# A change to a kernel

A Trainium2 kernel in raw Bass. Each change is traced through the code before it is run; then its result is given, and at the end why.

## The inputs

From the reference program:

~~~python
kernel_name = 'mk_adaln_d2_jaxref_r8_3ce3ea'
~~~

The reference program's inputs, by name, type and shape:

~~~text
L0_attn_x: float32 [16, 256, 128]
L0_attn_Wq: float32 [128, 128]
L0_attn_bq: float32 [128]
L0_attn_Wk: float32 [128, 128]
L0_attn_bk: float32 [128]
L0_attn_Wv: float32 [128, 128]
L0_attn_bv: float32 [128]
L0_attn_Wpos: float32 [128, 128]
L0_attn_Wout: float32 [128, 128]
L0_attn_bout: float32 [128]
L0_attn_u_bias: float32 [16, 8]
L0_attn_v_bias: float32 [16, 8]
L0_attn_ln_gamma: float32 [128]
L0_attn_ln_beta: float32 [128]
L0_ffn_router_w: float32 [8, 128]
L0_ffn_w_gate: float32 [8, 256, 128]
L0_ffn_w_up: float32 [8, 256, 128]
L0_ffn_w_down: float32 [8, 128, 256]
L0_c: float32 [16, 128]
L0_wmod: float32 [128, 768]
L1_attn_wq: float32 [128, 128]
L1_attn_bq: float32 [128]
L1_attn_wk: float32 [128, 128]
L1_attn_bk: float32 [128]
L1_attn_wv: float32 [128, 128]
L1_attn_bv: float32 [128]
L1_attn_wo: float32 [128, 128]
L1_attn_bo: float32 [128]
L1_ffn_w_gate: float32 [352, 128]
L1_ffn_w_up: float32 [352, 128]
L1_ffn_w_down: float32 [128, 352]
L1_c: float32 [16, 128]
L1_wmod: float32 [128, 768]
~~~

## The kernel

This version passes the check below. Parts that the changes do not touch are left out, as marked.

~~~python
from contextlib import ExitStack
import numpy as np
import concourse.bass as bass
from concourse import mybir
F32 = mybir.dt.float32
F16 = mybir.dt.float16
I32 = mybir.dt.int32
ALU = mybir.AluOpType
ACT = mybir.ActivationFunctionType
AX_X = mybir.AxisListType.X
B, T, D = 16, 256, 128
H, DH = 16, 8
N = B * T
NT = N // 128
PAIRS = NT // 2
IL = 128 // B
HID, E = 256, 8
FF = 352
NPOS = 2 * T - 1
ND = D + H
SCALE = float(DH) ** -0.5
# ... lines 22 to 24 left out
VW = DH + 1
BANKS = (0, 4, 1, 5, 2, 6, 3, 7)
NAT_K, NAT_QV, NAT_QU = 0, 2, 4
def shape_constants():
    c = np.zeros((128, C_TOT), np.float32)
    pos = np.arange(T, dtype=np.float32)[:, None]
    div = np.exp(np.arange(0, D, 2, dtype=np.float32) * np.float32(-np.log(10000.0) / D))
    ang = (pos * div).astype(np.float32)
    near = np.stack([np.sin(ang), np.cos(ang)], -1).reshape(T, D)
    far = np.stack([np.sin(-ang), np.cos(-ang)], -1).reshape(T, D)
    c[:, C_POS:C_POS + NPOS] = np.concatenate([near[::-1], far[1:]], 0).T
    r = np.arange(128)
    c[:, C_BD:C_BD + 128] = (r[:, None] // DH == r[None, :] // DH)
    c[:, C_ID:C_ID + 128] = np.eye(128)
    return c
class Chain:
    def __init__(self, eng, sem):
        self.eng, self.sem, self.n, self.base = eng, sem, 0, 0
    def __call__(self, ins):
        self.n += 1
        ins.then_inc(self.sem, 1)
        self.eng.wait_ge(self.sem, self.base + self.n)
# ... lines 47 to 57 stand in the diff
    def sb(name, shape, dt, ctx):
        return ctx.enter_context(nc.sbuf_tensor(name, shape, dt))
    def sem(name):
        return outer.enter_context(nc.semaphore(name))
    with outer:
        R1 = sb("R1", [128, N], F32, outer)
        R2 = sb("R2", [128, NT, D], F32, outer)
        CON = sb("CON", [128, C_TOT], F32, outer)
        MOD = [sb(f"MOD{l}", [128, 6, D], F32, outer) for l in range(2)]
        LNS = sb("LNS", [128, D], F32, outer)
# ... lines 68 to 76 left out
        R1_bi = R1[:, :].rearrange("p (i b) -> p b i", b=B)
        NUM = R1[:, :].rearrange("p (b q s a) -> p q s a b", q=8, s=4, a=8)
        at = ExitStack()
        REG = sb("REG", [128, 12288], F32, at)
# ... lines 81 to 85 left out
        NQB = sb("NQB", [128, N], F16, at)
        PT = sb("PT", [128, 2, 512], F16, at)
        XP = [sb(f"XP{j}", [128, N], F16, at) for j in range(2)]
        XC = [sb(f"XC{j}", [128, N], F16, at) for j in range(2)]
        YP = [sb(f"YP{j}", [128, N], F16, at) for j in range(2)]
        YC = [sb(f"YC{j}", [128, N], F16, at) for j in range(2)]
        KC = [sb(f"KC{j}", [128, 4, T], F16, at) for j in range(2)]
        TB = [sb(f"TB{j}", [128, 320], F16, at) for j in range(2)]
        TM = [sb(f"TM{j}", [128, 288], F16, at) for j in range(2)]
        KM = [sb(f"KM{j}", [128, T], F16, at) for j in range(2)]
        V = sb("V", [128, B * 2 * H * VW + 32], F32, at)
        MX = [sb(f"MX{j}", [128, 32], F32, at) for j in range(2)]
        NEG = [sb(f"NEG{j}", [128, 16], F16, at) for j in range(2)]
# ... lines 99 to 102 left out
        NAT = [REG[:, 2048 * j:2048 * j + 2048].bitcast(F16) for j in range(6)]
        OB = [REG[:, 1024 + 512 * j:1024 + 512 * j + 512] for j in range(2)]
        TMP = [REG[:, 512 * j:512 * j + 512] for j in range(2)]
        VB = V[:, 0:B * 2 * H * VW].rearrange("p (b j h e) -> p b j h e", b=B, j=2, e=VW)
# ... lines 107 to 112 left out
        WGN = sb("WGN", [128, 16, 128], F32, mo)
        WUN = sb("WUN", [128, 16, 128], F32, mo)
        WDN = sb("WDN", [128, 16, 128], F32, mo)
# ... lines 116 to 118 left out
        W2 = [sb(f"W2{j}", [128, 2, 16, 128], F16, mo) for j in range(3)]
        XH = sb("XH", [128, 2, N], F16, mo)
        RN = sb("RN", [E, 128], F32, mo)
        RT = sb("RT", [128, E], F32, mo)
        RT2 = sb("RT2", [128, 2, E], F16, mo)
# ... lines 124 to 129 left out
        HH = [sb(f"HH{j}", [128, 2, 512], F16, mo) for j in range(4)]
# ... lines 131 to 140 left out
        QT = sb("QT", [128, N], F32, l1)
        KN = sb("KN", [128, B, 2, 128], F32, l1)
        VN = sb("VN", [128, B, 2, 130], F32, l1)
        EX = [sb(f"EX{j}", [128, 512], F32, l1) for j in range(2)]
        RL = [sb(f"RL{j}", [128, 512], F32, l1) for j in range(2)]
        KVM = sb("KVM", [128, B, ND], F32, l1)
# ... lines 147 to 154 left out
        FN = sb("FN", [128, 6 * 128 + FF], F32, ff)
        WGU = sb("WGU", [128, 2, FF], F32, ff)
        WD1 = sb("WD1", [128, 3, 128], F32, ff)
        SGP = sb("SGP", [128, 2, FF], F32, ff)
        HQ = [sb(f"HQ{j}", [128, 2, FF], F32, ff) for j in range(2)]
        XT = [sb(f"XT{j}", [128, 2, 128], F32, ff) for j in range(2)]
        HT = sb("HT", [128, 2, 3, 128], F32, ff)
        pair_buffers = [[QS[j][:, 2 * FF * v:2 * FF * (v + 1)].rearrange("p (k s) -> p k s", s=16) for j in range(2)]
                        + [AM[j][:, 2 * FF // 16 * v:2 * FF // 16 * (v + 1)] for j in range(3)] for v in range(2)]
        gate_up = PS[:, 0:4, 0:FF].rearrange("p (u w) f -> p u w f", w=2)
# ... lines 165 to 171 stand in the diff
        pe_prep, prep_done = sem("pe_prep"), sem("prep_done")
        h_ready, t_done, t_evac = sem("h_ready"), sem("t_done"), sem("t_evac")
        var_ready, rstd_ready = sem("var_ready"), sem("rstd_ready")
        proj, high_done, stage, v_mm, v_done = (sem(s) for s in ("proj", "high_done", "stage", "v_mm", "v_done"))
        zeroed = sem("zeroed")
        x_in = [sem(f"x_in{p}") for p in range(2)]
        y_in = [sem(f"y_in{p}") for p in range(2)]
        max_mm, max_done, neg_ready = (sem(s) for s in ("max_mm", "max_done", "neg_ready"))
        neg_in = [sem(f"neg_in{i}") for i in range(2)]
        st_mm, exp_done, pv_mm, ev_done = (sem(s) for s in ("st_mm", "exp_done", "pv_mm", "ev_done"))
        den_out, den_in, rec_ready, rec_out, rec_in, norm_done, num_out = (sem(s) for s in (
            "den_out", "den_in", "rec_ready", "rec_out", "rec_in", "norm_done", "num_out"))
        o_in, o_mm, o_add = sem("o_in"), sem("o_mm"), sem("o_add")
        ld_moe, ld_l1, ld_ff = (sem(s) for s in ("ld_moe", "ld_l1", "ld_ff"))
        m_tr, m_ev, lg_mm, cmb = sem("m_tr"), sem("m_ev"), sem("lg_mm"), sem("cmb")
        gu_mm, sg_done, h_done, y_mm, acc_done = (sem(s) for s in ("gu_mm", "sg_done", "h_done", "y_mm", "acc_done"))
        l_q, l_ex, l_qd, l_kv, l_kvd, l_kk, l_kkd = (sem(s) for s in (
            "l_q", "l_ex", "l_qd", "l_kv", "l_kvd", "l_kk", "l_kkd"))
        l_nd, l_ndd, l_o, l_od = (sem(s) for s in ("l_nd", "l_ndd", "l_o", "l_od"))
        f_w, f_tr, f_ev, f_gu, f_sg, f_h, f_ht, f_hv, f_y, f_out = (sem(s) for s in (
            "f_w", "f_tr", "f_ev", "f_gu", "f_sg", "f_h", "f_ht", "f_hv", "f_y", "f_out"))
        stored = sem("stored")
        block = outer.enter_context(nc.Block())
        x_tok = a["L0_attn_x"].rearrange("b (n l) d -> l b n d", l=IL)
# ... lines 196 to 202 stand in the diff
            for l in range(2):
                sp.dma_start(CTR[0:16, l, :], a[f"L{l}_c"]).then_inc(ld_c, 16)
                sp.dma_start(WMOD[l], a[f"L{l}_wmod"]).then_inc(ld_c, 16)
            for l in range(IL):
                sp.dma_start(R2[B * l:B * (l + 1), :, :], x_tok[l]).then_inc(ld_x, 16)
            for i, w in enumerate(("Wq", "Wk", "Wv", "Wpos", "Wout")):
                sp.dma_start(WN[:, i, :], a["L0_attn_" + w]).then_inc(ld_w, 16)
            for i, v in enumerate(("bq", "bk", "u_bias", "v_bias", "ln_gamma", "ln_beta")):
                src = a["L0_attn_" + v]
                src = src.rearrange("(p o) -> p o", o=1) if len(src.shape) == 1 else \
                    src.rearrange("h (d o) -> (h d) o", o=1)
# ... lines 214 to 279 stand in the diff
            sp.dma_start(WDN[:, :, :].rearrange("p (e c) k -> p e (c k)", e=E),
                         a["L0_ffn_w_down"].rearrange("e d k -> d e k")).then_inc(ld_moe, 16)
            sp.dma_start(RN[:, :], a["L0_ffn_router_w"]).then_inc(ld_moe, 16)
            sp.wait_ge(acc_done, 2 + 8 * E)
            for i, w in enumerate(("wq", "wk", "wv", "wo")):
                sp.dma_start(L1W[:, i, :], a["L1_attn_" + w]).then_inc(ld_l1, 16)
            sp.dma_start(BQ1[:, :], a["L1_attn_bq"].rearrange("(p o) -> p o", o=1)).then_inc(ld_l1, 16)
            sp.dma_start(BKV[:, 0:128], a["L1_attn_bk"].partition_broadcast(128)).then_inc(ld_l1, 16)
            sp.dma_start(BKV[:, 128:256], a["L1_attn_bv"].partition_broadcast(128)).then_inc(ld_l1, 16)
            sp.dma_start(BO1[:, :], a["L1_attn_bo"].partition_broadcast(128)).then_inc(ld_l1, 16)
            sp.wait_ge(l_od, 8)
            sp.wait_ge(zeroed, 14)
            for k, w in enumerate(("gate", "up")):
                src = a["L1_ffn_w_" + w]
                at0 = 384 * k
                sp.dma_start(FN[:, at0:at0 + 256].rearrange("p (c d) -> p c d", c=2),
                             src[0:256, :].rearrange("(c p) d -> p c d", p=128)).then_inc(ld_ff, 16)
                sp.dma_start(FN[0:96, at0 + 256:at0 + 384], src[256:FF, :]).then_inc(ld_ff, 16)
            sp.dma_start(FN[:, 768:768 + FF], a["L1_ffn_w_down"]).then_inc(ld_ff, 16)
            with sp.Fori(0, NT // 4) as c:
                sp.wait_ge(f_out, 2 * c + 3)
                for l in range(IL):
                    sp.dma_start(out_tok[l][:, bass.ds(4 * c, 4), :],
                                 R2[B * l:B * (l + 1), bass.ds(4 * c, 4), :]).then_inc(stored, 16)
            sp.wait_ge(stored, 16 * IL * (NT // 4))
        @block.gpsimd
        def _(gp):
            for t in (*YP, *YC, *XP, *XC):
                gp.memset(t[:, :].bitcast(F32), 0.0).then_inc(zeroed, 1)
            for t in TM:
                gp.memset(t[:, :].bitcast(F32), 0.0).then_inc(zeroed, 1)
            gp.memset(LN[:, 5, :], -0.5).then_inc(zeroed, 1)
            gp.wait_ge(zeroed, 11)
            for t in KC:
                gp.memset(t[96:97, :, :], 1.0).then_inc(zeroed, 1)
            gp.wait_ge(zeroed, 13)
            def inverse_root(n):
                for half in range(2):
                    tiles = slice(NT // 2 * half, NT // 2 * (half + 1))
                    gp.wait_ge(var_ready, 2 * n - 1 + half)
                    gp.tensor_tensor(LN[:, 2, tiles], LN[:, 1, tiles], LN[:, 5, tiles], ALU.pow).then_inc(root_done, 1)
                    gp.wait_ge(root_done, 2 * n - 1 + half)
                    gp.tensor_tensor(LN[:, 3, tiles], LN[:, 0, tiles], LN[:, 2, tiles], ALU.mult).then_inc(rstd_ready, 1)
            def shifted(order, dst, shift, ready):
                for c in range(8):
                    gp.wait_ge(scale_done, 8 * order + c + 1)
                    t = dst[:, 4 * c:4 * c + 4, :]
                    gp.tensor_tensor(t, t, shift.unsqueeze(1).to_broadcast([128, 4, D]), ALU.add).then_inc(ready, 1)
            def residual_bias(bias, gate, x, done):
                gp.tensor_tensor(bias, bias, gate, ALU.mult).then_inc(bias_done, 1)
                gp.wait_ge(bias_done, done)
# ... lines 331 to 333 left out
                last.then_inc(bias_done, 1)
                gp.wait_ge(bias_done, done + 1)
            def residual(products, x, tmp, done):
                for c in range(8):
                    gp.wait_ge(products, c + 1)
                    gp.tensor_tensor(R2[:, 4 * c:4 * c + 4, :], tmp[c % 2].rearrange("p (n d) -> p n d", n=4),
                                     x[:, 4 * c:4 * c + 4, :], ALU.add).then_inc(done, 1)
            gp.memset(V[:, :], 1.0).then_inc(ones_set, 1)
            inverse_root(1)
            gp.wait_ge(mod_ready, 1)
            shifted(0, HN, MOD[0][:, 0, :], pre_ready)
# ... lines 345 to 350 stand in the diff
                gp.wait_ge(den_out, 16 * (h + 1))
                gp.dma_start(RC[h % 2][:, :], den_d[h % 2].rearrange("(p x) -> p x", p=128)).then_inc(den_in, 16)
            def normalise(h):
                p = h % 2
                gp.wait_ge(rec_ready, h + 1)
                gp.dma_start(rec_d[p].rearrange("(p x) -> p x", p=128), RC[p][:, :]).then_inc(rec_out, 16)
                gp.wait_ge(rec_out, 16 * (h + 1))
                for g in range(4):
                    gp.dma_start(RB[p][32 * g:32 * g + 32, :],
                                 rec_d[p, 1024 * g:1024 * g + 1024].partition_broadcast(32)).then_inc(rec_in, 16)
# ... lines 361 to 363 left out
                for g in range(4):
                    gp.dma_start(R1[DH * h:DH * h + DH, :].rearrange("p (c g x) -> p c g x", c=4, g=4)[:, :, g],
                                 EV[p][32 * g:32 * g + DH, :].rearrange("p (c x) -> p c x", c=4)).then_inc(num_out, 16)
            for h in range(H):
# ... lines 368 to 370 left out
            normalise(H - 1)
            residual(o_mul, R2, TMP, o_add)
# ... lines 373 to 376 left out
            for c in range(LOW_POOL):
                gp.wait_ge(m_ev, c + 1)
                w, k4 = c // 4, slice(4 * (c % 4), 4 * (c % 4) + 4)
                gp.tensor_tensor(W2[w][:, 1, k4, :], (WGT, WUT, WDT)[w][:, k4, :], W2[w][:, 0, k4, :],
                                 ALU.subtract).then_inc(w_low, 1)
            gp.wait_ge(m_ev, 13)
            gp.tensor_tensor(RT2[:, 1, :], RT[:, :], RT2[:, 0, :], ALU.subtract).then_inc(w_low, 1)
# ... lines 384 to 389 left out
            residual(l_mul, R2, [CT[j][:, :] for j in range(2)], l_od)
            gp.wait_ge(l_od, 8)
            gp.memset(FN[:, :], 0.0).then_inc(zeroed, 1)
# ... lines 393 to 395 left out
            def stationary(m, v):
                gp.tensor_copy(XT[v][:, :, :], R1[:, bass.ds(256 * m, 256)].rearrange("p (u t) -> p u t", u=2)).then_inc(f_xt, 1)
            def scale_hidden(m, v):
                gp.wait_ge(f_round, m + 1)
# ... lines 400 to 414 left out
        def _(act):
# ... lines 416 to 419 left out
            def centre(k, src, dst, done, before=0):
                for n in range(NT):
                    if n % (NT // 2) == 0:
                        act.wait_ge(rstd_ready, 2 * k - 1 + n // (NT // 2))
                    last = A(dst[:, n, :], src[:, n, :], ACT.Identity, bias=LN[:, 3, n:n + 1], scale=LN[:, 2, n:n + 1])
                    if n % 4 == 3:
                        last.then_inc(done, 1)
            act.wait_ge(ld_x, 128)
            centre(1, R2, HN, centred)
            centre(2, HN, HN, h_ready)
            act.wait_ge(ld_col, 128)
            for c in range(8):
                act.wait_ge(t_done, c + 1)
                A(R1[:, 512 * c:512 * c + 512], banks[4 + c % 2][:, :], ACT.Identity,
                  bias=COL[:, 5:6], scale=COL[:, 4:5]).then_inc(t_evac, 1)
            for c in range(24):
                kind, chunk, bank = projection(c)
                act.wait_ge(proj, c + 1)
                if kind == 1:
                    A(NQB[:, :].rearrange("p (b i) -> p b i", b=B)[:, :, 32 * chunk:32 * chunk + 32],
                      bank.rearrange("p (i b) -> p b i", b=B), ACT.Identity, bias=VEC3[:, 1:2])
                A(NAT[2 * kind][:, 512 * chunk:512 * chunk + 512], bank, ACT.Identity,
                  bias=VEC3[:, kind:kind + 1]).then_inc(high_done, 1)
            def shift_row(n, half):
# ... lines 444 to 462 stand in the diff
                    act.wait_ge(o_mm, c - 1)
                A(OB[c % 2].rearrange("p (q a b) -> p q a b", q=4, a=8), NUM[:, c % 2::2, c // 2], ACT.Copy).then_inc(o_in, 1)
            centre(3, R2, HN1, centred)
            for c in range(12):
                act.wait_ge(m_tr, c + 1)
                w, k4 = c // 4, slice(4 * (c % 4), 4 * (c % 4) + 4)
                t = banks[c % 2][:, :].rearrange("p (w i) -> p w i", w=4)
                A(W2[w][:, 0, k4, :], t, ACT.Copy, scale=WS)
                A((WGT, WUT, WDT)[w][:, k4, :], t, ACT.Copy, scale=WS).then_inc(m_ev, 1)
# ... lines 472 to 474 left out
            for c in range(8):
                act.wait_ge(t_done, 8 + c + 1)
                cols = slice(512 * c, 512 * c + 512)
                A(XH[:, 0, cols], banks[4 + c % 2][:, :], ACT.Copy)
                A(R1[:, cols], banks[4 + c % 2][:, :], ACT.Copy).then_inc(t_evac, 1)
            act.wait_ge(gap_ready, 1)
            A(M1[2][:, :, :], M1[2][:, :, :], ACT.Exp).then_inc(cmb, 1)
            def high_hidden(tc, k):
                act.wait_ge(hb_done, 16 * tc + k + 3)
                act.wait_ge(y_mm, 8 * tc + k // 2 + 1)
                A(HH[k % 4][:, 0, :], HB[k % 2][:, :], ACT.Copy).then_inc(hi_done, 1)
            with act.Fori(0, 8) as tc:
                for k in range(16):
                    act.wait_ge(gu_mm, 16 * tc + k + 1)
                    act.wait_ge(hb_done, 16 * tc + k + 1)
# ... lines 490 to 493 left out
            centre(4, R2, HN2, centred)
            for c in range(8):
                act.wait_ge(t_done, 16 + c + 1)
                A(R1[:, 512 * c:512 * c + 512], banks[4 + c % 2][:, :], ACT.Copy).then_inc(t_evac, 1)
# ... lines 498 to 509 left out
            for c in range(8):
                act.wait_ge(l_tr, c + 1)
                A(R1_bi[:, 2 * c:2 * c + 2, :], banks[6 + c % 2].rearrange("p (b i) -> p b i", b=2), ACT.Copy).then_inc(l_ev, 1)
            centre(5, R2, HN3, centred)
            def evacuate_x(chunks):
                for c in chunks:
                    act.wait_ge(t_done, 24 + c + 1)
                    A(R1[:, 512 * c:512 * c + 512], banks[4 + c % 2][:, :], ACT.Copy).then_inc(t_evac, 1)
# ... lines 518 to 538 left out
        def _(pe):
# ... lines 540 to 545 left out
            pe.wait_ge(prep_done, 1)
# ... lines 547 to 554 left out
            pe.wait_ge(prep_done, 3)
            mm(banks[7][:, 0:NPOS], WPT[:, :], CON[:, C_POS:C_POS + NPOS], start=True, stop=True).then_inc(pe_prep, 1)
            def transposes(k, src, chunks=range(8)):
                for c in chunks:
                    pe.wait_ge(h_ready, 8 * k + c + 1)
                    if c >= 2:
                        pe.wait_ge(t_evac, 8 * k + c - 1)
                    for j in range(4):
                        last = tr(banks[4 + c % 2][:, 128 * j:128 * j + 128], src[:, 4 * c + j, :], ident)
                    last.then_inc(t_done, 1)
            transposes(0, HN)
            pe.wait_ge(t_evac, 8)
            for c in range(24):
                kind, chunk, bank = projection(c)
# ... lines 569 to 575 stand in the diff
                if c >= 2:
                    pe.wait_ge(v_done, c - 1)
                for j in range(4):
                    b, jt = 2 * c + j // 2, j % 2
                    last = mm(banks[6 + c % 2][:, 128 * j:128 * j + 128],
                              R1_bi[:, b, 128 * jt:128 * jt + 128], WVT[:, :], start=True, stop=True)
                last.then_inc(v_mm, 1)
            pe.wait_ge(stage, 24)
            pe.wait_ge(v_done, 8)
            def maximum_scores(h, kk):
                p, n = h % 2, 16 * h + kk
                if kk == 0:
                    pe.wait_ge(y_in[p], Y_LOADS * (h // 2 + 1))
                if n >= 2:
                    pe.wait_ge(max_done, n - 1)
                yp = YP[p][:, :].rearrange("p (m a) -> p a m", a=32)
                yc = YC[p][:, :].rearrange("p (m a) -> p a m", a=32)
                for half in range(2):
                    a = 2 * kk + half
                    o = banks[4 + kk % 2][:, T * half:T * half + T]
                    mm(o, yp[:, a], TM[p][:, 31 - a:31 - a + T], start=True, stop=False)
                    last = mm(o, yc[:, a], KM[p][:, :], start=False, stop=True)
                last.then_inc(max_mm, 1)
            def scores(h, k):
# ... lines 600 to 606 stand in the diff
                if k % 2 == 0 and g >= 2:
                    pe.wait_ge(exp_done, g - 1)
                o = ST[g % 2][:, k % 2, :]
                o_pos = o.rearrange("p (b s a) -> p a s b", s=4, a=8)
                xp = XP[p][:, :].rearrange("p (s a b) -> p a s b", s=4, b=B)
                for a in range(8):
                    y0 = 128 * jt - (8 * bank + a) + 63
                    mm(o_pos[:, a], TB[p][0:96, y0:y0 + 128], xp[0:96, 8 * bank + a], start=(a == 0), stop=False,
                       skip_group_check=True)
                xc = XC[p][:, :].rearrange("p (b s k a) -> p k b s a", s=4, k=8, a=8)
                for c in range(4):
                    last = mm(o[:, 128 * c:128 * c + 128].rearrange("p (b s a) -> p b s a", b=4, s=4),
                              KC[p][0:97, c, 128 * jt:128 * jt + 128], xc[0:97, bank, 4 * c:4 * c + 4],
                              start=False, stop=(c == 3), skip_group_check=True)
                if k % 2:
                    last.then_inc(st_mm, 1)
            def context_part(h, jt, half):
# ... lines 624 to 627 left out
                p = P[jt].rearrange("p (q b x) -> p b q x", q=8, b=B)
                for b in range(8 * half, 8 * half + 8):
                    c, g = b // 4, b % 4
                    v0 = ((b * 2 + jt) * H + h) * VW
                    last = mm(PV[32 * g:32 * g + 32, c, :].rearrange("p (q x) -> p q x", q=8), V[:, v0:v0 + 32], p[:, b],
                              start=(jt == 0 and c % 2 == 0), stop=(jt == 1), skip_group_check=True)
                if half:
                    last.then_inc(pv_mm, 1)
            for kk in range(16):
                maximum_scores(0, kk)
# ... lines 638 to 645 stand in the diff
                    if k in (11, 14):
                        context_part(h, 0, int(k == 14))
            context_part(H - 1, 1, 0)
            context_part(H - 1, 1, 1)
            for c in range(8):
                pe.wait_ge(o_in, c + 1)
                if c >= 2:
                    pe.wait_ge(o_mul, c - 1)
                for j in range(4):
                    last = mm(banks[2 + c % 2][:, 128 * j:128 * j + 128], OB[c % 2][:, 128 * j:128 * j + 128], WOT[:, :],
# ... lines 656 to 658 left out
            for c in range(12):
                if c >= 2:
                    pe.wait_ge(m_ev, c - 1)
                src = (WGN, WUN, WDN)[c // 4]
                for j in range(4):
                    last = tr(banks[c % 2][:, 128 * j:128 * j + 128], src[:, 4 * (c % 4) + j, :], ident)
# ... lines 665 to 669 left out
            pe.wait_ge(w_low, LOW_POOL + 1)
            pe.wait_ge(w_low_dve, 12 - LOW_POOL)
            pe.wait_ge(x_high, 8)
            for n in range(NT):
                cols = slice(128 * n, 128 * n + 128)
                o = banks[6][:, 2 * E * n:2 * E * n + 2 * E]
                mm(o, XH[:, 0, cols], RT2[:, :, :], start=(n == 0), stop=False, skip_group_check=True)
                last = mm(o[:, 0:E], XH[:, 1, cols], RT2[:, 0, :], start=False, stop=True, skip_group_check=True)
# ... lines 678 to 682 left out
            def experts_up(tc, k):
                pe.wait_ge(hb_done, 16 * tc + k + 1)
                x = [XH[:, s, bass.ds(512 * tc, 512)] for s in range(2)]
# ... lines 686 to 698 left out
            def experts(tc, first):
                for k in range(16):
                    experts_up(tc, k)
                    if k % 2 == 0:
                        if k >= 4:
                            expert_down(tc, k // 2 - 2)
                        elif not first:
# ... lines 706 to 714 left out
            for c in range(8):
                if c >= 2:
                    pe.wait_ge(l_qd, c - 1)
                mm(banks[c % 2], L1W[:, 0, :], R1[:, 512 * c:512 * c + 512], start=True, stop=True).then_inc(l_q, 1)
            for b in range(B):
                if b >= 2:
                    pe.wait_ge(l_kvd, 2 * (b - 1))
                for jt in range(2):
                    last = mm(banks[2 + b % 2][:, 256 * jt:256 * jt + 256], R1_bi[:, b, 128 * jt:128 * jt + 128],
                              L1W[:, 1:3, :], start=True, stop=True)
                last.then_inc(l_kv, 1)
            for b in range(B):
# ... lines 727 to 735 left out
            q_bi = QT[:, :].rearrange("p (i b) -> p b i", b=B)
            def turn_attention(c):
                pe.wait_ge(l_ndd, c + 1)
                if c >= 2:
                    pe.wait_ge(l_ev, c - 1)
                for j in range(4):
                    last = tr(banks[6 + c % 2][:, 128 * j:128 * j + 128], CT[c % 2][:, 128 * j:128 * j + 128], ident)
                last.then_inc(l_tr, 1)
# ... lines 744 to 756 left out
            pe.wait_ge(l_ev, 8)
            for c in range(8):
                if c >= 2:
                    pe.wait_ge(l_mul, c - 1)
                for j in range(4):
                    n = 4 * c + j
                    last = mm(banks[4 + c % 2][:, 128 * j:128 * j + 128], R1[:, 128 * n:128 * n + 128], L1W[:, 3, :],
# ... lines 764 to 813 left out
        def _(ve):
            TT, TS, STT = nc.vector.tensor_tensor, nc.vector.tensor_scalar, nc.vector.scalar_tensor_tensor
            step = Chain(ve, dve)
            ve.sem_inc(hb_done, 2)
            ve.sem_inc(acc_done, 2)
            def statistics(src, half):
                tiles = slice(NT // 2 * half, NT // 2 * (half + 1))
                for n in range(tiles.start, tiles.stop):
                    last = nc.vector.bn_stats(STAT[:, n, :], src[:, n, :])
# ... lines 823 to 832 left out
            def scaled(order, dst, scale):
                for c in range(8):
                    ve.wait_ge(centred, 8 * order + c + 1)
                    t = dst[:, 4 * c:4 * c + 4, :]
                    TT(t, t, scale.unsqueeze(1).to_broadcast([128, 4, D]), ALU.mult).then_inc(scale_done, 1)
# ... lines 838 to 844 left out
            last.then_inc(prep_done, 1)
# ... lines 846 to 861 left out
            nc.vector.tensor_copy(VEC3[:, 0:1], COL[:, 1:2]).then_inc(prep_done, 1)
            ve.sem_inc(mod_ready, 1)
# ... lines 864 to 873 left out
            ve.sem_inc(prep_done, 1)
            ve.wait_ge(pe_prep, 4)
            step(nc.vector.tensor_copy(PT[:, 0, 0:NPOS], banks[7][:, 0:NPOS]))
            step(TT(PT[:, 1, 0:NPOS], banks[7][:, 0:NPOS], PT[:, 0, 0:NPOS], ALU.subtract))
            ve.sem_inc(prep_done, 1)
            for c in range(24):
                kind, chunk, bank = projection(c)
                cols = slice(512 * chunk, 512 * chunk + 512)
                ve.wait_ge(high_done, c + 1)
                STT(NAT[2 * kind + 1][:, cols], bank, VEC3[:, kind:kind + 1], NAT[2 * kind][:, cols],
                    ALU.add, ALU.subtract).then_inc(stage, 1)
            ve.wait_ge(ones_set, 1)
            for c in range(8):
                ve.wait_ge(v_mm, c + 1)
                TT(VB[:, 2 * c:2 * c + 2, :, :, 0:DH], banks[6 + c % 2].rearrange("p (b j h e) -> p b j h e", b=2, j=2, e=DH),
                   BVR[:, :].rearrange("p (h e) -> p h e", e=DH).unsqueeze(1).unsqueeze(1).to_broadcast([128, 2, 2, H, DH]),
                   ALU.add).then_inc(v_done, 1)
            def maximum(h, kk):
                ve.wait_ge(max_mm, 16 * h + kk + 1)
                nc.vector.tensor_reduce(MX[h % 2][:, 2 * kk:2 * kk + 2],
                                        banks[4 + kk % 2].rearrange("p (a j) -> p a j", a=2), AX_X, ALU.max)\
                    .then_inc(max_done, 1)
            def negate(h, half):
                ve.wait_ge(max_done, 16 * h + 8 * half + 8)
                if h:
                    ve.wait_ge(neg_in[half], 16 * h)
                TS(NEG[half][:, :], MX[h % 2][:, 16 * half:16 * half + 16], -1.0, None, ALU.mult).then_inc(neg_ready, 1)
            def evacuate_context(h):
# ... lines 902 to 907 stand in the diff
                nc.vector.reciprocal(RC[h % 2][:, :], RC[h % 2][:, :]).then_inc(rec_ready, 1)
            for kk in range(16):
                maximum(0, kk)
                if kk % 8 == 7:
                    negate(0, kk // 8)
            for h in range(H):
                if h + 1 < H:
                    for kk in range(16):
                        maximum(h + 1, kk)
                        if kk % 8 == 7:
                            negate(h + 1, kk // 8)
                        if kk == 3 and h >= 2:
                            inverse_sums(h - 2)
                        if kk == 9 and h:
# ... lines 922 to 925 left out
            inverse_sums(H - 2)
            evacuate_context(H - 1)
            inverse_sums(H - 1)
# ... lines 929 to 933 left out
            for c in range(8):
                ve.wait_ge(o_mm, c + 1)
                gate_projection(c, banks[2 + c % 2], MOD[0][:, 2, :], TMP[c % 2], o_mul, o_add)
# ... lines 937 to 941 left out
            for c in range(LOW_POOL, 12):
                ve.wait_ge(m_ev, c + 1)
                w, k4 = c // 4, slice(4 * (c % 4), 4 * (c % 4) + 4)
                TT(W2[w][:, 1, k4, :], (WGT, WUT, WDT)[w][:, k4, :], W2[w][:, 0, k4, :], ALU.subtract).then_inc(w_low_dve, 1)
            for c in range(8):
                ve.wait_ge(t_evac, 8 + c + 1)
                cols = slice(512 * c, 512 * c + 512)
                TT(XH[:, 1, cols], R1[:, cols], XH[:, 0, cols], ALU.subtract).then_inc(x_high, 1)
# ... lines 950 to 954 left out
            def best(src, onehot, top, rank):
                step(nc.vector.tensor_reduce(top[:, :, 0], src[:, :, :], AX_X, ALU.max))
                step(TT(onehot[:, :, :], src[:, :, :], top[:, :, :].to_broadcast(wide), ALU.is_ge))
# ... lines 958 to 982 left out
            def hidden_product(tc, k):
# ... lines 984 to 986 left out
                STT(HB[k % 2][:, :], banks[2 + k % 2], 1.0 / WS, SG[k % 2][:, :], ALU.mult, ALU.mult).then_inc(hb_done, 1)
            def low_hidden(tc, k):
                ve.wait_ge(hi_done, 16 * tc + k + 1)
                TT(HH[k % 4][:, 1, :], HB[k % 2][:, :], HH[k % 4][:, 0, :], ALU.subtract).then_inc(h_done, 1)
            def finish(tc):
# ... lines 992 to 995 left out
                x4 = R2[:, bass.ds(4 * tc, 4), :]
                TT(x4, x4, ACC2[:, :, :], ALU.add).then_inc(cmbt, 1)
            def chunk(tc, first):
                for e in range(E):
# ... lines 1000 to 1005 left out
                    elif e == 1:
# ... lines 1007 to 1009 left out
                        nc.vector.tensor_copy(CMBT[:, :, :], CMB[:, bass.ds(4 * tc, 4), :]).then_inc(cmbt, 1)
                        ve.wait_ge(cmbt, 3 * tc + 1)
                    elif e > 1:
                        weigh(tc, e - 2)
                low_hidden(tc, 15)
            chunk(0, True)
            with ve.Fori(1, 8) as tc:
                chunk(tc, False)
# ... lines 1018 to 1024 left out
            def feature_map(dst, e, r, done):
                STT(dst, e, 1.0, r, ALU.min, ALU.add).then_inc(done, 1)
# ... lines 1027 to 1030 left out
            def keys_values(b):
                ve.wait_ge(l_kv, b + 1)
                kv = banks[2 + b % 2].rearrange("p (j s d) -> p j s d", j=2, s=2)
                for s, dst in enumerate((KN[:, b, :, :], VN[:, b, :, 0:128])):
# ... lines 1035 to 1044 left out
            for b in range(B):
                if b + 1 < B:
                    keys_values(b + 1)
                key_features(b)
            for b in range(B):
                ve.wait_ge(l_kkm, b + 1)
                TT(KVM[:, b, 0:D], banks[4 + b % 2][:, 0:128], blockdiag, ALU.mult).then_inc(l_kkd, 1)
                TS(KVM[:, b, D:], blockdiag[:, 0:D:DH], banks[4 + b % 2][:, 128:129], None, ALU.mult).then_inc(l_kkd, 1)
            for c in range(8):
# ... lines 1054 to 1058 left out
                if c >= 2:
                    ve.wait_ge(l_tr, c - 1)
                step(TS(z, nd[:, :, :, D:], 1e-6, None, ALU.add))
                step(nc.vector.reciprocal(z, z))
                TT(CT[c % 2][:, :].rearrange("p (b j h e) -> p b j h e", b=2, j=2, e=DH),
                   nd[:, :, :, 0:D].rearrange("p b j (h e) -> p b j h e", e=DH),
                   z.unsqueeze(4).to_broadcast([128, 2, 2, H, DH]), ALU.mult).then_inc(l_ndd, 1)
            for c in range(8):
                ve.wait_ge(l_o, c + 1)
                gate_projection(c, banks[4 + c % 2], MOD[1][:, 2, :], CT[c % 2][:, :], l_mul, l_od)
# ... lines 1069 to 1099 left out
            for c in range(4):
                k = slice(BLOCKS * c, BLOCKS * (c + 1))
# ... lines 1102 to 1108 left out
            def hidden(m, v, before):
# ... lines 1110 to 1118 left out
                rounded.then_inc(f_round, 1)
                assert loop_step.n == steps_hidden, loop_step.n
            def output(m):
# ... lines 1122 to 1124 left out
                x = R2[:, bass.ds(2 * m, 2), :]
# ... lines 1126 to 1138 left out
_OUTS = [((B, T, D), "float32")]
def kernel(**inputs):
# ... lines 1141 to 1146 left out
    for name in inputs:
        x = _np.ascontiguousarray(inputs[name])
        arrays[f"in_{name}"] = x
        aps[name] = nc.dram_tensor(f"in_{name}", x.shape, _mybir.dt.from_np(x.dtype), kind="ExternalInput").ap()
    shape, dtype = _OUTS[0]
    out = nc.dram_tensor("out_0", shape, _mybir.dt.from_np(_np.dtype(dtype)), kind="ExternalOutput").ap()
# ... lines 1153 to 1155 left out
~~~

## The check

Each version is built for the chip and then run in the instruction-level simulator with its race detector on. The run must end, and the outputs must be finite and agree with the reference within bounds. A version can fail by a data race, a semaphore race, a deadlock, NaN or inf, wrong values, a read of memory that it has not written, or a refusal by the build. The simulator fills memory that was never written with NaN and refuses most reads of bytes that still belong to an earlier tile.

## Change 1, to the kernel above

~~~diff
--- before.py
+++ after.py
@@ -47,11 +47,11 @@
 def adaln_program(nc, a, out):
     consts = nc.inline_tensor(shape_constants(), name="shape_constants").ap()
     khi_d = nc.dram_tensor("keys_high", [128, N], F16, kind="Internal").ap()
-    k4_d = nc.dram_tensor("keys_strips", [2, 4, 128, 1024], F16, kind="Internal").ap()
-    qv_d = nc.dram_tensor("queries_position", [2, 128, N], F16, kind="Internal").ap()
-    qu_d = nc.dram_tensor("queries_content", [2, 128, N], F16, kind="Internal").ap()
+    k4_d = nc.dram_tensor("keys_strips", [H, 4, 3, DH, 1024], F16, kind="Internal").ap()
+    qv_d = nc.dram_tensor("queries_position", [H, 2, DH, N], F16, kind="Internal").ap()
+    qu_d = nc.dram_tensor("queries_content", [H, 2, DH, N], F16, kind="Internal").ap()
     qvb_d = nc.dram_tensor("queries_position_batched", [128, N], F16, kind="Internal").ap()
-    pos_d = nc.dram_tensor("positions_split", [2, 128, 512], F16, kind="Internal").ap()
+    pos_d = nc.dram_tensor("positions_split", [H, 3, DH, 512], F16, kind="Internal").ap()
     den_d = nc.dram_tensor("sums", [2, N], F32, kind="Internal").ap()
     rec_d = nc.dram_tensor("inverse_sums", [2, N], F32, kind="Internal").ap()
     outer = ExitStack()
@@ -165,7 +165,7 @@
         ff.close()
         ld_x, ld_con, ld_w, ld_c, ld_col = (sem(s) for s in ("ld_x", "ld_con", "ld_w", "ld_c", "ld_col"))
         dve, pool, act_s, pe_s = sem("dve_step"), sem("pool_step"), sem("act_step"), sem("pe_step")
-        nat_out, pos_out, ones_set, w_low, hb_done, hi_done, x_high, f_round, l_tr, l_ev, root_done, centred, scale_done, mod_ready, bias_done, o_mul, l_mul, w_low_dve = (sem(s) for s in ("nat_out", "pos_out", "ones_set", "w_low", "hb_done", "hi_done", "x_high", "f_round", "l_tr", "l_ev", "root_done", "centred", "scale_done", "mod_ready", "bias_done", "o_mul", "l_mul", "w_low_dve"))
+        khi_first, k_first, khi_out, k_out, qvb_out, qv_out, qu_out, pos_out, ones_set, w_low, hb_done, hi_done, x_high, f_round, l_tr, l_ev, root_done, centred, scale_done, mod_ready, bias_done, o_mul, l_mul, w_low_dve = (sem(s) for s in ("khi_first", "k_first", "khi_out", "k_out", "qvb_out", "qv_out", "qu_out", "pos_out", "ones_set", "w_low", "hb_done", "hi_done", "x_high", "f_round", "l_tr", "l_ev", "root_done", "centred", "scale_done", "mod_ready", "bias_done", "o_mul", "l_mul", "w_low_dve"))
         cmbt, loop_dve = sem("cmbt"), sem("loop_dve")
         loop_per = [0]
         pre_ready, gap_ready, l_kkm, f_xt, f_q = (sem(s) for s in ("pre_ready", "gap_ready", "l_kkm", "f_xt", "f_q"))
@@ -196,7 +196,11 @@
         out_tok = out.rearrange("b (n l) d -> l b n d", l=IL)
         def projection(c):
             return c // 8, c % 8, banks[(0, 1, 2, 3, 4, 5)[c % 6]]
-        X_LOADS, Y_LOADS = 16 * (12 + 12 + 3 + 3), 16 * (8 + 16 + 2)
+        PARTS = (0, 1, 0)
+        X_FIRST, X_LOADS = 16 * (12 + 12 + 2), 16 * (8 + 8 + 2)
+        Y_LOADS = 16 * (8 + 16 + 2)
+        def key_row(b):
+            return 8 * (4 * (b % 4) + b // 4)
         @block.sync
         def _(sp):
             sp.dma_start(CON[:, :], consts).then_inc(ld_con, 16)
@@ -214,66 +218,97 @@
                 sp.dma_start(COL[:, i:i + 1], src).then_inc(ld_col, 16)
             for dst, v in ((BVR, "bv"), (BOUT, "bout")):
                 sp.dma_start(dst[:, :], a["L0_attn_" + v].partition_broadcast(128)).then_inc(ld_col, 16)
-            def score_operands(h):
-                p, done, rows = h % 2, x_in[h % 2], slice(DH * h, DH * h + DH)
-                for k, part in enumerate((0, 1, 0)):
-                    for j in range(4):
-                        to = slice(32 * k + 8 * j, 32 * k + 8 * j + 8)
-                        sp.dma_start(XP[p][to, 1024 * (3 - j):1024 * (3 - j) + 1024],
-                                     qv_d[part, rows, 1024 * (3 - j):1024 * (3 - j) + 1024]).then_inc(done, 16)
-                        sp.dma_start(XC[p][to, :].rearrange("p (c w i) -> p c w i", c=4, w=4)[:, :, j],
-                                     qu_d[part, rows, :].rearrange("p (c w i) -> p c w i", c=4, w=4)[:, :, j]).then_inc(done, 16)
+            def positions(h):
+                p = h % 2
+                src = pos_d[h]
+                window = bass.AP(src.tensor, src.offset, [[64, 4], [512, 3 * DH], [1, 319]])
+                sp.dma_start(TB[p][0:96, 0:319], window).then_inc(x_in[p], 16)
+                window = bass.AP(src.tensor, src.offset, [[32, 8], [512, DH], [1, 287]])
+                sp.dma_start(TM[p][0:64, 0:287], window).then_inc(y_in[p], 16)
+            def key_operands(h):
+                sp.dma_start(KC[h % 2][0:96, :, :].rearrange("p c j -> p (c j)"),
+                             k4_d[h].rearrange("w k d x -> (w k d) x")).then_inc(x_in[h % 2], 16)
+            def maximum_keys(h):
+                sp.dma_start(KM[h % 2][:, :], khi_d[DH * h:DH * h + DH, :].rearrange("d (n j) -> n d j", n=B))\
+                    .then_inc(y_in[h % 2], 16)
+            def maximum_queries(h, src):
+                for s in range(8):
+                    sp.dma_start(YP[h % 2][8 * (7 - s):8 * (7 - s) + 8, :].rearrange("p (b s a) -> p s b a", b=B, s=8)[:, s],
+                                 src.rearrange("p (b s a) -> p s b a", b=B, s=8)[:, s]).then_inc(y_in[h % 2], 16)
+            def first_position_queries(h):
+                p, rows = h % 2, slice(DH * h, DH * h + DH)
+                for j in range(4):
+                    cols = slice(1024 * (3 - j), 1024 * (3 - j) + 1024)
+                    for k, part in enumerate(PARTS):
+                        to = 24 * j + 8 * k
+                        sp.dma_start(XP[p][to:to + 8, cols], NAT[NAT_QV + part][rows, cols]).then_inc(x_in[p], 16)
+            def first_content_queries(h):
+                p, rows = h % 2, slice(DH * h, DH * h + DH)
+                for w in range(4):
+                    for k, part in enumerate(PARTS):
+                        to = 24 * w + 8 * k
+                        sp.dma_start(XC[p][to:to + 8, :].rearrange("p (c w i) -> p w c i", c=4, w=4)[:, w],
+                                     NAT[NAT_QU + part][rows, :].rearrange("p (c w i) -> p w c i", c=4, w=4)[:, w]).then_inc(x_in[p], 16)
+            def score_queries(h):
+                p = h % 2
+                both, high = qv_d[h].rearrange("k d x -> (k d) x"), qv_d[h, 0]
+                for j in range(4):
+                    cols = slice(1024 * (3 - j), 1024 * (3 - j) + 1024)
+                    sp.dma_start(XP[p][24 * j:24 * j + 16, cols], both[:, cols]).then_inc(x_in[p], 16)
+                    sp.dma_start(XP[p][24 * j + 16:24 * j + 24, cols], high[:, cols]).then_inc(x_in[p], 16)
+                both, high = (t.rearrange("p (c w i) -> p w c i", c=4, w=4)
+                              for t in (qu_d[h].rearrange("k d x -> (k d) x"), qu_d[h, 0]))
+                xc = XC[p][:, :].rearrange("p (c w i) -> p w c i", c=4, w=4)
+                for w in range(4):
+                    sp.dma_start(xc[24 * w:24 * w + 16, w], both[:, w]).then_inc(x_in[p], 16)
+                    sp.dma_start(xc[24 * w + 16:24 * w + 24, w], high[:, w]).then_inc(x_in[p], 16)
+            sp.wait_ge(prep_done, 4)
+            for k, part in enumerate((0, 0, 1)):
+                sp.dma_start(pos_d[:, k, :, 0:NPOS], PT[:, part, 0:NPOS]).then_inc(pos_out, 16)
+            sp.wait_ge(pos_out, 48)
+            sp.wait_ge(zeroed, 10)
+            for h in range(2):
+                positions(h)
+            sp.wait_ge(high_done, 8)
+            sp.dma_start(khi_d[0:2 * DH, :], NAT[NAT_K][0:2 * DH, :]).then_inc(khi_first, 16)
+            sp.wait_ge(stage, 8)
+            for h in range(2):
                 for k, part in enumerate((0, 0, 1)):
-                    to = slice(32 * k, 32 * k + 32)
-                    src = k4_d[part, :, rows, :]
-                    sp.dma_start(KC[p][to, :, :], src.rearrange("w d (c j) -> w d c j", c=4)).then_inc(done, 16)
-                    src = pos_d[part, rows, :]
-                    window = bass.AP(src.tensor, src.offset, [[64, 4], [512, DH], [1, 319]])
-                    sp.dma_start(TB[p][to, 0:319], window).then_inc(done, 16)
-            def maximum_operands(h):
-                p, done, rows = h % 2, y_in[h % 2], slice(DH * h, DH * h + DH)
-                sp.dma_start(KM[p][:, :], khi_d[rows, :].rearrange("d (b j) -> b d j", b=B)).then_inc(done, 16)
-                src = pos_d[0, rows, :]
-                window = bass.AP(src.tensor, src.offset, [[32, 8], [512, DH], [1, 287]])
-                sp.dma_start(TM[p][0:64, 0:287], window).then_inc(done, 16)
-                for s in range(8):
-                    sp.dma_start(YP[p][8 * (7 - s):8 * (7 - s) + 8, :].rearrange("p (b s a) -> p s b a", b=B, s=8)[:, s],
-                                 qvb_d[rows, :].rearrange("p (b s a) -> p s b a", b=B, s=8)[:, s]).then_inc(done, 16)
-                for b in range(B):
-                    cols = slice(T * b, T * b + T)
-                    sp.dma_start(YC[p][8 * b:8 * b + 8, cols], qu_d[0, rows, cols]).then_inc(done, 16)
-            sp.wait_ge(prep_done, 4)
-            for part in range(2):
-                sp.dma_start(pos_d[part, :, 0:NPOS], PT[:, part, 0:NPOS]).then_inc(pos_out, 16)
-            sp.wait_ge(stage, 8)
-            sp.dma_start(khi_d, NAT[NAT_K]).then_inc(nat_out, 16)
+                    sp.dma_start(k4_d[h, :, k].rearrange("w d x -> d w x"),
+                                 NAT[NAT_K + part][DH * h:DH * h + DH, :].rearrange("p (w x) -> p w x", w=4)).then_inc(k_first, 16)
+            sp.wait_ge(khi_first, 16)
+            for h in range(2):
+                maximum_keys(h)
+            sp.wait_ge(high_done, 16)
+            maximum_queries(0, NQB[0:DH, :])
             sp.wait_ge(stage, 16)
-            sp.wait_ge(high_done, 24)
-            sp.dma_start(qvb_d, NQB[:, :]).then_inc(nat_out, 16)
+            first_position_queries(0)
+            sp.wait_ge(k_first, 16 * 6)
+            key_operands(0)
             sp.wait_ge(stage, 24)
-            sp.dma_start(qu_d[0], NAT[NAT_QU]).then_inc(nat_out, 16)
-            sp.wait_ge(pos_out, 32)
-            sp.wait_ge(nat_out, 48)
-            sp.wait_ge(zeroed, 10)
-            maximum_operands(0)
-            for part in range(2):
-                for w in range(4):
-                    sp.dma_start(k4_d[part, w].rearrange("p (c j) -> p c j", c=4),
-                                 NAT[NAT_K + part].rearrange("p (c w j) -> p c w j", c=4, w=4)[:, :, w]).then_inc(nat_out, 16)
-            sp.dma_start(qv_d[0], NAT[NAT_QV]).then_inc(nat_out, 16)
-            sp.dma_start(qv_d[1], NAT[NAT_QV + 1]).then_inc(nat_out, 16)
-            sp.dma_start(qu_d[1], NAT[NAT_QU + 1]).then_inc(nat_out, 16)
-            sp.wait_ge(nat_out, 16 * 14)
-            score_operands(0)
-            maximum_operands(1)
-            for h in range(H):
+            first_content_queries(0)
+            maximum_queries(1, NQB[DH:2 * DH, :])
+            first_position_queries(1)
+            first_content_queries(1)
+            key_operands(1)
+            for h in range(1, H):
+                if h == 1:
+                    sp.wait_ge(khi_out, 16)
+                    sp.wait_ge(k_out, 16 * 12)
+                    sp.wait_ge(qvb_out, 16)
+                    sp.wait_ge(qv_out, 32)
+                    sp.wait_ge(qu_out, 32)
                 if h + 1 < H:
-                    if h >= 1:
-                        sp.wait_ge(st_mm, 8 * h)
-                    score_operands(h + 1)
-                if h + 2 < H:
-                    sp.wait_ge(max_mm, 16 * (h + 1))
-                    maximum_operands(h + 2)
+                    sp.wait_ge(max_mm, 16 * h)
+                    maximum_keys(h + 1)
+                    maximum_queries(h + 1, qvb_d[DH * h + DH:DH * h + 2 * DH, :])
+                    for b in range(B):
+                        sp.dma_start(YC[(h + 1) % 2][key_row(b):key_row(b) + 8, T * b:T * b + T],
+                                     qu_d[h + 1, 0, :, T * b:T * b + T]).then_inc(y_in[(h + 1) % 2], 16)
+                    sp.wait_ge(st_mm, 8 * h)
+                    positions(h + 1)
+                    key_operands(h + 1)
+                    score_queries(h + 1)
             sp.wait_ge(o_add, 8)
             sp.dma_start(WGN[:, :, :], a["L0_ffn_w_gate"].rearrange("e (c p) d -> p (e c) d", p=128)).then_inc(ld_moe, 16)
             sp.dma_start(WUN[:, :, :], a["L0_ffn_w_up"].rearrange("e (c p) d -> p (e c) d", p=128)).then_inc(ld_moe, 16)
@@ -345,6 +380,21 @@
             inverse_root(2)
             gp.wait_ge(h_ready, 8)
             residual_bias(BOUT[:, :], MOD[0][:, 2, :], R2, 1)
+            rest = slice(2 * DH, 128)
+            gp.wait_ge(high_done, 8)
+            gp.dma_start(khi_d[rest, :], NAT[NAT_K][rest, :]).then_inc(khi_out, 16)
+            gp.wait_ge(stage, 8)
+            for k, part in enumerate((0, 0, 1)):
+                for w in range(4):
+                    gp.dma_start(k4_d[2:H, w, k], NAT[NAT_K + part][rest, 1024 * w:1024 * w + 1024]).then_inc(k_out, 16)
+            gp.wait_ge(high_done, 16)
+            gp.dma_start(qvb_d[rest, :], NQB[rest, :]).then_inc(qvb_out, 16)
+            gp.wait_ge(stage, 16)
+            for part in range(2):
+                gp.dma_start(qv_d[2:H, part], NAT[NAT_QV + part][rest, :]).then_inc(qv_out, 16)
+            gp.wait_ge(stage, 24)
+            for part in range(2):
+                gp.dma_start(qu_d[2:H, part], NAT[NAT_QU + part][rest, :]).then_inc(qu_out, 16)
             def sums_to_dram(h):
                 gp.wait_ge(ev_done, h + 1)
                 gp.dma_start(den_d[h % 2].rearrange("(g x) -> g x", g=4), EV[h % 2][DH:128:32, :]).then_inc(den_out, 16)
@@ -444,19 +494,31 @@
                 act.wait_ge(neg_ready, 2 * n + half + 1)
                 row = XC[n % 2][96:97, :].rearrange("p (m t a) -> p t m a", t=2, a=16)
                 act.dma_start(row[:, half], NEG[half][:, :]).then_inc(neg_in[half], 16)
+            def content_rows(h, src, batches):
+                for b in batches:
+                    act.dma_start(YC[h % 2][key_row(b):key_row(b) + 8, T * b:T * b + T],
+                                  src[:, T * b:T * b + T]).then_inc(y_in[h % 2], 16)
             act.wait_ge(zeroed, 10)
+            act.wait_ge(high_done, 24)
+            for h in range(2):
+                content_rows(h, NAT[NAT_QU][DH * h:DH * h + DH, :], range(B))
             shift_row(0, 0)
             shift_row(0, 1)
-            act.wait_ge(nat_out, 16 * 14)
             for h in range(H):
                 for u in range(8):
                     jt, up = u // 4, u % 4
                     act.wait_ge(st_mm, 8 * h + u + 1)
                     if up == 0 and h:
                         act.wait_ge(pv_mm, 2 * h + jt - 1)
+                    elif u == 0:
+                        act.wait_ge(khi_out, 16)
+                        act.wait_ge(k_out, 16 * 12)
+                    elif u == 4:
+                        act.wait_ge(qv_out, 32)
+                        act.wait_ge(x_in[1], X_FIRST)
                     A(P[jt][:, 1024 * up:1024 * up + 1024].rearrange("p (k x) -> p k x", k=2), ST[u % 2], ACT.Exp).then_inc(exp_done, 1)
-                    if u >= 6 and h + 1 < H:
-                        shift_row(h + 1, u - 6)
+                    if u in (4, 6) and h + 1 < H:
+                        shift_row(h + 1, (u - 4) // 2)
             act.wait_ge(num_out, 64 * H)
             for c in range(8):
                 if c >= 2:
@@ -569,7 +631,8 @@
                 if c >= 6:
                     pe.wait_ge(stage, c - 5)
                 mm(bank, (WKT, WQT, WQT)[kind][:, :],
-                   R1[:, 512 * chunk:512 * chunk + 512] if kind == 1 else R1_bi[:, 2 * chunk:2 * chunk + 2, :],
+                   (R1_bi[:, 8 * (chunk % 2) + chunk // 2:8 * (chunk % 2) + chunk // 2 + 5:4, :],
+                    R1[:, 512 * chunk:512 * chunk + 512], R1_bi[:, 2 * chunk:2 * chunk + 2, :])[kind],
                    start=True, stop=True).then_inc(proj, 1)
             pe.wait_ge(prep_done, 4)
             for c in range(8):
@@ -600,7 +663,7 @@
                 p, g = h % 2, 8 * h + k // 2
                 jt, bank = k // 8, BANKS[k % 8]
                 if k == 0:
-                    pe.wait_ge(x_in[p], X_LOADS * (h // 2 + 1))
+                    pe.wait_ge(x_in[p], X_FIRST + X_LOADS * (h // 2))
                     pe.wait_ge(neg_in[0], 16 * (h + 1))
                 elif k == 2:
                     pe.wait_ge(neg_in[1], 16 * (h + 1))
@@ -638,8 +701,8 @@
             for h in range(H):
                 for k in range(16):
                     scores(h, k)
-                    if h + 1 < H and k < 14:
-                        for kk in range(16 * k // 14, 16 * (k + 1) // 14):
+                    if h + 1 < H and k < 12:
+                        for kk in range(16 * k // 12, 16 * (k + 1) // 12):
                             maximum_scores(h + 1, kk)
                     if h and k in (3, 6):
                         context_part(h - 1, 1, int(k == 6))
@@ -902,6 +965,10 @@
                 ve.wait_ge(pv_mm, 2 * h + 2)
                 if h >= 2:
                     ve.wait_ge(num_out, 64 * (h - 1))
+                elif h == 0:
+                    ve.wait_ge(qu_out, 32)
+                    ve.wait_ge(x_in[1], X_FIRST)
+                    ve.wait_ge(y_in[1], Y_LOADS)
                 nc.vector.tensor_copy(EV[h % 2].rearrange("p (c x) -> p c x", c=4), PV).then_inc(ev_done, 1)
             def inverse_sums(h):
                 ve.wait_ge(den_in, 16 * (h + 1))
~~~

### Trace

**Step 1, hunks in order.**
- DRAM scratch: `k4_d` becomes [H,4,3,DH,1024], `qv_d`/`qu_d` [H,2,DH,N], `pos_d` [H,3,DH,512].
- Semaphores: `nat_out` goes; `khi_first, k_first, khi_out, k_out, qvb_out, qv_out, qu_out` come.
- Constants: `X_FIRST`, `X_LOADS`, `Y_LOADS`, `PARTS`, `key_row`.
- SP: new loaders. Heads 0 and 1 come mostly straight from `NAT`/`NQB`, later heads from DRAM.
- Pool: stores rows 16..127 of `NAT` and `NQB`.
- ACT: 32 `YC` loads, waits before the first `P` writes, `shift_row` at u = 4 and 6.
- PE: a permuted batch order for K, a new `x_in` count, maxima spread over k < 12.
- VE: three waits before `EV` of head 0.

**Step 2, load counts.** Does each wait equal its increments? x_in[0], head 0: `positions` 1, `key_operands` 1, `first_position_queries` 4·3 = 12, `first_content_queries` 12, so 26 = 12+12+2. Head 2: 1+1+8+8 = 18 = `X_LOADS`/16. Head 14 is waited at X_FIRST + 7·X_LOADS, which is 26 + 126 loads. y_in: TM 1, KM 1, YP 8, YC 16 gives 26 for every head, with ACT supplying YC for heads 0 and 1. k_first: 2·3 = 6. k_out: 3·4 = 12. qv_out and qu_out: 2 each, waited at 32. pos_out: 3, waited at 48. Every count agrees.

**Step 3, K permutation.** `R1_bi[:, 8*(chunk%2)+chunk//2 : ... +5 : 4]`: chunk 0 takes batches 0,4; chunk 1 takes 8,12; chunk 2 takes 1,5; chunk 7 takes 11,15 with stop 16. Position n therefore holds batch 4(n%4)+n//4, and the inverse is 4(b%4)+b//4. `key_row(b)` is 8 times that, and KM is filled as `n d j`, rows 8n+d. For b = 6, n = 9, row 72, and position 9 holds 4·1+2 = 6. The YC block and the KM row meet.

**Step 4, KC against XC.** `NAT` columns 1024w + 256c + j are position 4w+c, which is batch 4c+w. KC row 24w+8k+d, strip c, holds that batch. XC row 24w+8k+d is filled only in columns (c,w,·), natural batch 4c+w, since kind 2 keeps `2*chunk:2*chunk+2`. The product in `scores` uses b = 4c..4c+3, so each batch meets its own strip. Key parts are (0,0,1) and query parts (0,1,0): high·high, high·low, low·high. V and `P` keep natural batch order.

**Step 5, XP against TB.** XP row 24j+8k+d has columns of s = 3-j. The window `[[64,4],[512,3*DH],[1,319]]` puts offset 64j at rows 24j+(k,d). Parts match in the same way. The last column read is 192+318 = 510, and for TM 224+286 = 510; `0:NPOS` writes 0..510, so column 511 is never read. TM takes only the first 8 rows of the head, part 0. The zero areas of XP and XC stay the same for all later heads, because `score_queries` writes the same blocks (16 + 8 rows per j or w).

**Step 6, operand shapes.** `k4_d[2:H, w, k]` is [14,8,1024] against 112 rows; `pos_d[:, k, :, 0:NPOS]` is [16,8,511] against 128. The partition-side pattern steps partitions in dim 0 only, and the DRAM side carries the split. `k4_d[h, :, k]` turned to `d w x` meets `p w x`, both [8,4,1024]. KC rows 0:96 merge (c j), contiguous. All are same-dtype copies, so SP and ACT may issue them.

**Step 7, DRAM and NAT reads before writes.** Is `khi_d` rows 0..15 read early? `sp.wait_ge(khi_first, 16)` precedes `maximum_keys`. Is `k4_d` of heads 0 and 1? `sp.wait_ge(k_first, 16 * 6)` precedes both. Heads 2 and up sit behind the five waits at h == 1. `NQB` at high_done 16: c = 15 writes NQB, then NAT[2] on ACT with the increment. The Trainium skill calls ScalarE's queue strict FIFO, and the increment is on the later instruction. NAT[NAT_QV+1] is read after stage 16, NAT[5] after stage 24, NAT[4] on ACT after high_done 24. pos_d is read after pos_out 48. Each read has its writer behind it.

**Step 8, overlay of NAT.** The lines defining `P` and `EV` are left out; the waits imply P[0] over NAT 0-1, P[1] over NAT 2-3, EV within NAT 4-5. Before P[0]: readers are khi_first, k_first, khi_out, k_out. The latter two are waited at u == 0; the first two were waited by SP before loads that PE waited on before st_mm. Before P[1]: `qv_out` 32 and `x_in[1]` X_FIRST, while head 0 is covered by PE's x_in[0]. Before EV: qu_out, x_in[1], y_in[1] cover content loads and ACT's YC loads for head 1; head 0 was waited by PE. EV[1] follows on the same VE. Nothing printed is left unordered.

**Step 9, buffer reuse.** In the trip h = 1, head 2 overwrites KM[0], YP[0], YC[0] after max_mm 16, when all of head 0's maxima are done. TB, TM, KC, XP and XC follow st_mm 8, when scores(0) are done, and TM's reader finished at max_mm 16. Trip h = 14: max_mm 224 frees head 13, st_mm 112 frees scores(13), and head 15 loads slot 1. Trip 15 does nothing.

**Step 10, earlier shift_row.** ACT at head h, u = 4 writes row 96 of XC[(h+1)%2], last read by scores(h-1), while st_mm is 8h+5. SP writes only rows 0..95. Can it hang? It needs maxima 0..7 of head h+1, which PE issues by k = 5 (16·6/12 = 8); u = 4 needs k = 9. Half 1 needs maximum 15, issued at k = 11; PE's k = 10 needs exp_done 8h+4, already given before u = 4. VE's evacuation after kk = 9 needs the context part of k = 6, while maximum 12 comes at k = 9. No cycle forms.

**Step 11, other cycles.** ACT's first shift_row needs neg_ready 1, thus y_in[0], and ACT's own 16 YC loads are issued before it. ACT's wait on x_in[1] at u == 4 depends on SP loads with no wait on exp_done. Pool's stores precede its den_out work and need only high_done and stage. VE's wait on x_in[1] ≥ X_FIRST cannot be met by head 3's increments in place of head 1's, because those follow st_mm 16, after PE saw all 26. The same holds for y_in[1] behind max_mm 32.

**Step 12, weighing.** No printed line yields a fault. The riskiest new access is the direct read of NAT for head 1 while `P` and `EV` are about to overwrite it; `act.wait_ge(x_in[1], X_FIRST)` and VE's three waits close it. The remaining doubt is the unseen layout of `P` and `EV`. The forecast is a pass.

Verdict before the run: it passes the check (chance of passing: 86 in 100).

### Result

The version passed the check. It also gave the right result on a Trainium2 chip.

## Why change 1 passed

A near version deadlocked:

~~~text
DeadlockException: Deadlock detected!
simulate(): machine quiescent with 13 timeline(s) still parked — deadlock:
  Core 0: PE waits for SP, SP waits for PE.
  The program has branches, so an instruction said to be still to come may never run.
  Core 0: PE is stuck at I-3106 (EventSemaphore, just before kernel.py:660): y_in0 (Sem155) is 576 and must be >= 832. SP I-236 (DMACopy, kernel.py:232) would add 16, but comes 19 instructions after I-216, where SP is stuck; 171 more instructions would add to it.
[cut]
~~~

From that version to this one:

~~~diff
--- before.py
+++ after.py
@@ -303,4 +303,7 @@
                     maximum_keys(h + 1)
                     maximum_queries(h + 1, qvb_d[DH * h + DH:DH * h + 2 * DH, :])
+                    for b in range(B):
+                        sp.dma_start(YC[(h + 1) % 2][key_row(b):key_row(b) + 8, T * b:T * b + T],
+                                     qu_d[h + 1, 0, :, T * b:T * b + T]).then_inc(y_in[(h + 1) % 2], 16)
                     sp.wait_ge(st_mm, 8 * h)
                     positions(h + 1)
@@ -517,8 +520,4 @@
                     if u in (4, 6) and h + 1 < H:
                         shift_row(h + 1, (u - 4) // 2)
-                    if h and h + 1 < H:
-                        if u == 0:
-                            act.wait_ge(max_mm, 16 * h)
-                        content_rows(h + 1, qu_d[h + 1, 0], range(2 * u, 2 * u + 2))
             act.wait_ge(num_out, 64 * H)
             for c in range(8):
~~~

The easiest break is liveness of `YC` for heads 2 and up. PE waits for all 26 `y_in` loads at `kk == 0`, which falls right after `scores(h, 0)`. Here SP issues the 16 `YC` loads after `sp.wait_ge(max_mm, 16 * h)` and ahead of `sp.wait_ge(st_mm, 8 * h)`. `max_mm` 16·h needs the maxima of heads up to h-1; PE issues the last of them during `scores(h-2)`, or before the head loop when h = 1, so nothing there needs `scores(h)`.

The near version put them on ACT: `content_rows(h + 1, ..., range(2 * u, 2 * u + 2))`, behind `act.wait_ge(st_mm, 8 * h + u + 1)`. At h = 1, u = 0 that needs st_mm 9, which PE gives only after k = 1. PE stands before k = 1, at `maximum_scores(2, 0)`.

The message fits: `y_in0` is 576 and must be >= 832. 832 is 2·416. 576 is 416 plus 10 loads (KM, eight YP, TM), and the missing 256 is exactly 16 `YC` loads.

The message names only PE and SP. ACT as the other party follows from the code; the message says that SP waits for PE, but the semaphore of its blocked wait is not printed. The rule, from the code: a load that PE awaits must not be issued behind a semaphore that PE raises only after that wait.

The trace in hindsight. Step 2 counted `y_in` at 26 for every head, and step 9 placed the `YC` writes after max_mm 16 in trip h = 1. Together they touch the deciding place, but no step tests that these loads arrive without help from `scores(h)`. Step 10 closes only the `shift_row` cycle, and step 11 only loads of heads 0 and 1. Its recounted numbers hold: maximum 12 at k = 9, maximum 15 at k = 11, exp_done 8h+4 before k = 10. Step 8 rested on left-out lines for where `P` and `EV` lie; the pass shows no conflict there in the simulator, and the chip gave the right result, without proving the layout guessed.

To carry over. When operand loads are moved between issuing queues, check for a later head that no load counted by the consumer's wait is issued behind a semaphore that needs, directly or through other engines, something the consumer raises only after that wait.
